# Causal rotary multi-head attention followed by a gated feed-forward with norms

A Trainium2 kernel in raw Bass, and a series of changes to it. Each change is traced through the code, then its result is given.

The attention part walks the heads in pairs, eight steps a head, with a `Fori` over pairs inside each batch and eight prologue steps under the head `(-1, 1)`, in which most of the weights are split and head 0 is projected. Most float32 operands are split into a high float32r part on the scalar engine and a low remainder on the vector engine or Pool, and most products are three matmuls on these parts. SP loads most of the inputs, saves the split weights to DRAM and swaps the halves of the rotary product by DMA into `swapped`; Pool adds the rotary sum and normalizes the probabilities. `plan_banks` fixes which PSUM bank each transpose, projection and score block uses, and semaphore counts that grow with the head number order the engines. Tensors freed by `pre.close()` share memory with tensors declared after it, and the feed-forward follows in a second block.

## The inputs

The reference program's inputs, by name, type and shape:

~~~text
L0_attn_x: float32 [4, 1024, 128]
L0_attn_w_aq: float32 [128, 8, 128]
L0_attn_w_ak: float32 [128, 8, 128]
L0_attn_w_av: float32 [128, 8, 128]
L0_attn_w_ao: float32 [8, 128, 128]
L0_ffn_w1_w: float32 [512, 128]
L0_ffn_w1_s: float32 [512]
L0_ffn_w2_w: float32 [512, 128]
L0_ffn_w2_s: float32 [512]
L0_ffn_h1_w: float32 [512, 512]
L0_ffn_h1_s: float32 [512]
L0_ffn_h2_w: float32 [512, 512]
L0_ffn_h2_s: float32 [512]
L0_ffn_w3_w: float32 [128, 512]
L0_ffn_w3_s: float32 [128]
~~~

## The kernel

This version passes the check below. Parts that the changes do not touch are left out, as marked.

~~~python
from contextlib import ExitStack
import concourse.bass as bass
import numpy as np
from concourse import mybir
F32 = mybir.dt.float32
F32R = mybir.dt.float32r
BF16 = mybir.dt.bfloat16
I32 = mybir.dt.int32
ACT = mybir.ActivationFunctionType
ALU = mybir.AluOpType
AX = mybir.AxisListType
B, T, M = 4, 1024, 128
H, D = 8, 128
HID = 512
P = 128
BANK = 512
HEADS = B * H
PAIRS_OF = H // 2
PAIRS = HEADS // 2
NI = T // P
CHUNKS = T // BANK
TOKENS = B * T
BLOCKS = TOKENS // P
HT = HID // P
EPS = 1e-5
FFN_AT = (0, HID, 2 * HID, (2 + HT) * HID, (2 + 2 * HT) * HID)
FFN_COLS = FFN_AT[4] + HT * M
SCORE_SCALE = 1.0 / D
MASKED = -1e30
QH, QL, KH, KL = range(4)
ROPE_TILES = [(0, 0), (1, 0), (0, 1), (1, 1)]
QK_STEP = (0, 0, 2, 2)
SUM_STEP = (2, 2, 4, 5)
HIGH_STEP = (3, 3, 5, 6)
LOW_STEP = (3, 4, 6, 7)
V_STEP = (4, 5, 6, 6)
PV0_PIECES = {6: range(0, 2), 7: range(2, 4)}
PV1_PIECES = {1: range(0, 2), 2: range(2, 4), 3: range(4, 8)}
ADD0_STEP, ADD1_STEP = 0, 4
LEND1 = (6, 7, 0)
LEND3 = (1, 2)
FILLS_OF = [1 if i < 4 else 2 for i in range(NI)]
FIRST_FILL = [sum(FILLS_OF[:i]) for i in range(NI)]
NT = sum(FILLS_OF)
NQK, NV = len(QK_STEP), len(V_STEP)
PV_BANK = 7
def plan_banks():
    uses = {}
    last = dict.fromkeys(range(PV_BANK), 0)
    for off in range(2):
        for s in range(NI):
            ib, tile_off = (s + 2) % NI, off + (s + 2) // NI
            first = 2 * (ib % 2)
            lent = [bank for bank, free in ((1, LEND1), (3, LEND3)) if s in free]
            after = ([("t", off, FIRST_FILL[s] + k) for k in range(FILLS_OF[s])]
                     + [("qk", off + 1, j) for j in range(NQK) if QK_STEP[j] == s]
                     + [("v", 0, c) for c in range(NV) if V_STEP[c] == NI * off + s])
            for use in [("s", tile_off, ib)] + after:
                if use[0] == "s":
                    uses[use] = [first, first + 1] if ib >= 4 else [first]
                else:
                    uses[use] = [min([4, 5, 6] + lent, key=lambda b: last[b])]
                for bank in uses[use]:
                    last[bank] = len(uses)
    return uses
USES = plan_banks()
ORDER = list(USES)
def build(nc, xT, x_tok, w_q, w_k, w_vT, w_o, rope, ident_in, mask_in, f1, f2, g1, g2, f3, scales, out):
    qk_split = nc.dram_tensor("qk_split", (H, P, 4, P), F32, kind="Internal").ap()
    v_split = nc.dram_tensor("v_split", (H // 2, P, 2, 2 * P), F32, kind="Internal").ap()
    ctx = ExitStack()
    with ctx:
        def sem(name):
            return ctx.enter_context(nc.semaphore(name))
        rT = ctx.enter_context(nc.sbuf_tensor("rT", [P, TOKENS], F32))
        ident = ctx.enter_context(nc.sbuf_tensor("ident", [P, P], F32))
        ffn_raw = ctx.enter_context(nc.sbuf_tensor("ffn_raw", [P, FFN_COLS], F32))
        ffn_loaded = sem("ffn_loaded")
        attn = ctx.enter_context(ExitStack())
        attention(nc, attn, sem, rT, ident, qk_split, v_split, xT, w_q, w_k, w_vT, w_o, rope, ident_in, mask_in,
                  ffn_raw, (f1, f2, g1, g2, f3), ffn_loaded)
        attn.close()
        feed_forward(nc, ctx, sem, rT, ident, ffn_raw, ffn_loaded, x_tok, scales, out)
def attention(nc, ctx, sem, rT, ident, qk_split, v_split, xT, w_q, w_k, w_vT, w_o, rope_in, ident_in, mask_in,
              ffn_raw, ffn_weights, ffn_loaded):
    def sb(name, shape, dt=F32, where=ctx):
        return where.enter_context(nc.sbuf_tensor(name, shape, dt))
    rope = sb("rope", [P, 2, T])
    ident_r = sb("ident_r", [P, P], F32R)
    mask_r = sb("mask_r", [P, P], F32R)
    w_stage = sb("w_stage", [P, 2, 4, P], F32R)
    wv_stage = sb("wv_stage", [P, 2, 2 * P], F32R)
    x_moving = sb("x_moving", [P, 2, 2, T], F32R)
    qk = sb("qk", [P, 2, 2, 2, T], F32R)
    by_sin = sb("by_sin", [P, NQK, BANK])
    by_cos = sb("by_cos", [P, NQK, BANK])
    swapped = sb("swapped", [P, NQK, BANK])
    pre = ExitStack()
    raw_first = sb("raw_first", [P, T], F32, pre)
# ... lines 100 to 102 left out
    mask_f = sb("mask_f", [P, P], F32, pre)
    warm = sb("warm", [P, 1], F32, pre)
    pre.close()
    raw_x = [raw_first[:]] + [ffn_raw[:, b * T:(b + 1) * T] for b in range(B - 1)]
    pT1 = sb("pT1", [P, 2, 8, BANK], F32R)
    vals = sb("vals", [P, 2, NI, 2, P], F32R)
    pT = [sb("pT0", [P, 2, 4, BANK], F32R), pT1]
    probs = sb("probs", [P, 4, T])
    neg_max = sb("neg_max", [P, 2 * NI])
    row_sum = sb("row_sum", [P, 2 * NI])
    inv_sum = sb("inv_sum", [P, 2 * NI])
    psum = ctx.enter_context(nc.psum_tensor("psum", [P, 8 * BANK], F32))
    score_ps = psum[:, :4 * BANK].rearrange("p (s h c) -> p s h c", s=2, h=2)
    pv_ps = psum[:, PV_BANK * BANK:]
    taken = {b for j in range(NQK) for b in USES["qk", 2, j]}
    vo_bank = 2
    assert not taken & {vo_bank, vo_bank + 1}
    vo_ps = psum[:, vo_bank * BANK:(vo_bank + 2) * BANK]
    weight_parts = ((slice(0, 2), w_stage), (slice(2, H), qk_parts))
    qk_loaded = [sem("qk_loaded0"), sem("qk_loaded1")]
    vo_loaded, masks_loaded, rope_loaded = sem("vo_loaded"), sem("masks_loaded"), [sem("rope_loaded0"), sem("rope_loaded1")]
    x_loaded = [sem(f"x_loaded{b}") for b in range(B)]
    qk_high, qk_low, x_high, x_low = sem("qk_w_high"), sem("qk_w_low"), sem("x_high"), sem("x_low")
    vo_ready, vo_high, vo_low = sem("vo_ready"), sem("vo_high"), sem("vo_low")
    w_saved, warm_zero = sem("w_saved"), sem("warm_zero")
    r_zero, masks_ready = sem("r_zero"), sem("masks_ready")
    W_SAVED = 16 * (len(weight_parts) + 2)
    scores_ready = (sem("scores_ready"), NI)
    max_ready = (sem("max_ready"), NI)
    exp_done = (sem("exp_done"), NI)
    inv_ready = (sem("inv_ready"), NI)
    probs_ready = (sem("probs_ready"), NI)
    t_filled = (sem("t_filled"), NT)
    t_high = (sem("t_high"), NT)
    t_low = (sem("t_low"), NT)
    qk_projected = (sem("qk_projected"), NQK)
    cos_done = (sem("cos_done"), 4)
    sin_done = (sem("sin_done"), 4)
    rope_done = (sem("rope_done"), 4)
    rope_high = (sem("rope_high"), 4)
    rope_low = (sem("rope_low"), 4)
    v_projected = (sem("v_projected"), NV)
    v_high = (sem("v_high"), NV)
    v_low = (sem("v_low"), NV)
    pv_done = (sem("pv_done"), CHUNKS)
    pv_added = (sem("pv_added"), CHUNKS)
    swap_done = [(sem(f"swap_done{j}"), 32) for j in range(NQK)]
    w_staged = [(sem("w_staged0"), 16), (sem("w_staged1"), 16)]
    wv_staged = sem("wv_staged")
    pool_passed = sem("pool_passed")
    def score_halves(ib):
        width = (ib + 1) * P
        return (1, width) if width <= BANK else (2, width // 2)
    def number(head):
        return 2 * head[0] + head[1]
    def step_on(head, by):
        return head[0], head[1] + by
    def parity(head):
        return head[1] % 2
    def exists(head):
        n = number(head)
        return not isinstance(n, int) or 0 <= n < HEADS
    def wait_for(eng, signal, head, nth):
        semaphore, each = signal
        if exists(head):
            eng.wait_ge(semaphore, each * number(head) + nth + 1)
    def wait_for_pair(eng, signal, pair, nth):
        if not isinstance(pair, int) or pair >= 0:
            eng.wait_ge(signal[0], signal[1] * pair + nth + 1)
    def wait_for_swap(eng, head, tile):
        if exists(head):
            eng.wait_ge(swap_done[tile][0], 32 * number(head) + 32)
    def earlier(head, nth, by, each):
        return step_on(head, (nth - by) // each), (nth - by) % each
    def run_pairs(eng, body):
        for s in range(NI):
            body((-1, 1), s, 0)
        for b in range(B):
            steps(b, 0, body)
            with eng.Fori(1, PAIRS_OF - (b == B - 1)) as hp:
                steps(b, hp, body)
        steps(B - 1, PAIRS_OF - 1, body)
        for s in range(NI):
            body((PAIRS, 0), s, B)
    def steps(b, hp, body):
        for off in range(2):
            for s in range(NI):
                body((PAIRS_OF * b + hp, off), s, b)
    def rope_tasks(head, s, steps):
        found = []
        for j in range(NQK):
            later, at = divmod(steps[j], NI)
            if at == s and exists(step_on(head, 1 - later)):
                found.append((step_on(head, 1 - later), j))
        return found
    def v_tasks(head, s):
        return [c for c in range(NV) if V_STEP[c] == NI * head[1] + s and exists(head)]
    def is_first(head):
        return isinstance(head[0], int) and number(head) == 0
    def before_first(head):
        return isinstance(head[0], int) and head[0] < 0
    def odd_of_batch(head, b):
        return isinstance(head[0], int) and number(head) == H * b + 1 and b < B - 1
    def pair_exists(pair):
        return not isinstance(pair, int) or 0 <= pair < PAIRS
    def bank(*use):
        return psum[:, USES[use][0] * BANK:(USES[use][0] + 1) * BANK]
    def wait_for_banks(pe, pair, *use):
        for b in USES[use]:
            at, back = ORDER.index(use), pair
            while True:
# ... lines 214 to 216 left out
                if isinstance(back, int) and back < -1:
                    break
                kind, off, nth = ORDER[at]
                if b not in USES[ORDER[at]] or not (pair_exists(back) if kind == "v" else exists((back, off))):
                    continue
                if kind == "v":
                    wait_for_pair(pe, v_low, back, nth)
                else:
                    signal = {"t": t_low, "qk": cos_done, "s": exp_done}[kind]
                    wait_for(pe, signal, (back, off), nth)
                break
    def split_products(out_ap, left, right, first, last):
        terms = ((0, 0), (0, 1), (1, 0))
        for i, (a, b) in enumerate(terms):
            ins = nc.tensor.matmul(out_ap, left[a], right[b], start=first and i == 0, stop=last and i == 2)
        return ins
    with nc.Block() as block:
        @block.sync
        def _(sp):
            first, rest = slice(0, 2 * P), slice(2 * P, H * P)
            sp.dma_start(raw_w[:, 0, first], w_q[:, first]).then_inc(qk_loaded[0], 16)
            sp.dma_start(raw_w[:, 1, first], w_k[:, first]).then_inc(qk_loaded[0], 16)
            sp.dma_start(rope[:, :, :BANK], rope_in[:, :, :BANK]).then_inc(rope_loaded[0], 16)
            sp.dma_start(mask_f[:], mask_in).then_inc(masks_loaded, 16)
            sp.dma_start(ident[:], ident_in).then_inc(masks_loaded, 16)
            sp.dma_start(rope[:, :, BANK:], rope_in[:, :, BANK:]).then_inc(rope_loaded[1], 16)
            sp.dma_start(raw_w[:, 2], w_vT).then_inc(vo_loaded, 16)
            sp.dma_start(raw_w[:, 3], w_o).then_inc(vo_loaded, 16)
            sp.dma_start(raw_w[:, 0, rest], w_q[:, rest]).then_inc(qk_loaded[1], 16)
            sp.dma_start(raw_w[:, 1, rest], w_k[:, rest]).then_inc(qk_loaded[1], 16)
            def save_weights():
                for nth, (heads, parts) in enumerate(weight_parts):
                    sp.wait_ge(qk_low, nth + 1)
                    sp.dma_start(qk_split[heads].rearrange("h p k d -> p h k d"),
                                 parts[:].bitcast(F32)).then_inc(w_saved, 16)
                sp.wait_ge(vo_low, 1)
                for part in range(2):
                    sp.dma_start(v_split[:, :, part].rearrange("h p d -> p h d"),
                                 v_parts[:, part].bitcast(F32).rearrange("p (h d) -> p h d", d=2 * P)).then_inc(
                                     w_saved, 16)
            def stage_pair(b, hp):
                pair = PAIRS_OF * b + hp
                dynamic = not isinstance(hp, int)
                first = isinstance(pair, int) and pair == 0
                def stage_for_values():
                    src = v_parts[:, :, :2 * P].bitcast(F32) if first else v_split[hp] if not dynamic else \
                        v_split[bass.ds(sp.snap(hp + 0), 1)].rearrange("o p k d -> p (o k) d")
                    wait_for_pair(sp, v_projected, pair - 1, NV - 1)
                    if first:
                        sp.wait_ge(vo_low, 1)
                    sp.dma_start(wv_stage[:].bitcast(F32), src).then_inc(wv_staged, 16)
                for q in range(2):
                    head = (pair, q)
                    src = qk_split[bass.ds(sp.snap(2 * hp + q), 1)].rearrange("o p k d -> p (o k) d") if dynamic else \
                        qk_split[2 * hp + q]
                    if not first:
                        wait_for(sp, qk_projected, step_on(head, -2), NQK - 1)
                        sp.dma_start(w_stage[:, q].bitcast(F32), src).then_inc(w_staged[q][0], 16)
                    if q == 0 and not first:
                        stage_for_values()
                    for j in range(NQK):
                        wait_for(sp, sin_done, head, j)
                        for lo, hi in ((0, 64), (64, 0)):
                            sp.dma_start(swapped[lo:lo + 64, j], by_sin[hi:hi + 64, j]).then_inc(
                                swap_done[j][0], 16)
                    if q == 0 and first:
                        save_weights()
                        stage_for_values()
            stage_pair(0, 0)
            for b in range(1, B):
                sp.dma_start(raw_x[b], xT[:, b * T:(b + 1) * T]).then_inc(x_loaded[b], 16)
            sp.wait_ge(w_saved, W_SAVED)
            with sp.Fori(1, PAIRS_OF) as hp:
                stage_pair(0, hp)
            for b in range(1, B):
                if b == B - 1:
                    sp.wait_ge(x_low, B)
                    for base, src in zip(FFN_AT, ffn_weights):
                        sp.dma_start(ffn_raw[:, base:base + src.shape[1]], src).then_inc(ffn_loaded, 16)
                stage_pair(b, 0)
# ... lines 297 to 299 left out
        def _(pe):
            def scores(head, ib):
                wait_for(pe, rope_low, head, 1 if ib < 4 else 3)
                pair, off = head if ("s", head[1], ib) in USES else (head[0] - 1, head[1] + 2)
                wait_for_banks(pe, pair, "s", off, ib)
                q, k = ([qk[:, parity(head), which, part] for part in range(2)] for which in range(2))
                halves, half = score_halves(ib)
                for h in range(halves):
                    dst = score_ps[:, ib % 2, h, :half]
                    left = [a[:, ib * P:(ib + 1) * P] for a in q]
                    right = [a[:, h * half:(h + 1) * half] for a in k]
                    nc.tensor.matmul(dst, left[0], right[0], start=True, stop=False)
                    if h == halves - 1:
                        nc.tensor.matmul(dst[:, half - P:], ident_r[:], mask_r[:], start=False, stop=False)
                    nc.tensor.matmul(dst, left[0], right[1], start=False, stop=False)
                    last = nc.tensor.matmul(dst, left[1], right[0], start=False, stop=True)
                last.then_inc(scores_ready[0], 1)
            def transpose_probs(head, ib):
                wait_for(pe, probs_ready, head, ib)
                for f in range(FILLS_OF[ib]):
                    nth = FIRST_FILL[ib] + f
                    wait_for_banks(pe, head[0], "t", head[1], nth)
                    for jb in range(4 * f, min(4 * f + 4, ib + 1)):
                        last = nc.tensor.transpose(bank("t", head[1], nth)[:, (jb % 4) * P:(jb % 4 + 1) * P],
                                                   probs[:, ib % 4, jb * P:(jb + 1) * P], ident[:])
                    last.then_inc(t_filled[0], 1)
            def project_qk(running, nth):
                head = step_on(running, 1)
                if nth == 0:
                    pe.wait_ge(w_staged[parity(head)][0], 16 * (head[0] + head[1] // 2) + 16)
                    pe.wait_ge(x_low, number(head) // H + 1)
                wait_for_banks(pe, running[0], "qk", head[1], nth)
                w = w_stage[:, parity(head)]
                which, c = ROPE_TILES[nth]
                batch_parity = number(head) // H % 2
                if isinstance(batch_parity, int):
                    x = x_moving[:, batch_parity].rearrange("p a t -> p (a t)")
# ... lines 337 to 342 left out
            def project_v(pair, b, nth):
                if nth == 0:
                    pe.wait_ge(wv_staged, 16 * pair + 16)
                wait_for_banks(pe, pair, "v", 0, nth)
                for i in range(2):
                    t0 = (2 * nth + i) * P
                    last = split_products(bank("v", 0, nth)[:, i * 2 * P:(i + 1) * 2 * P],
                                          [x_moving[:, b % 2, part, t0:t0 + P] for part in range(2)],
                                          (wv_stage[:, 0], wv_stage[:, 1]), True, True)
                last.then_inc(v_projected[0], 1)
            def attend(head, chunk, key_blocks):
                if key_blocks[0] == 0:
                    wait_for(pe, t_low, head, NT - 1 if chunk else 3)
# ... lines 356 to 360 left out
                    last = split_products(pv_ps[:, i0:], [vals[:, part, jb, parity(head)] for part in range(2)],
                                          [pT[chunk][:, part, jb, i0:] for part in range(2)],
                                          jb == 0, jb == 4 * chunk + 3)
                if key_blocks[-1] == 4 * chunk + 3:
                    last.then_inc(pv_done[0], 1)
            def step(head, s, b):
                ahead = step_on(head, (s + 2) // NI)
                if before_first(head) and s == 1:
                    pe.wait_ge(vo_loaded, 32)
                    for h in range(H):
                        last = nc.tensor.matmul(vo_ps[:, h * P:(h + 1) * P], raw_w[:, 2, h * P:(h + 1) * P],
                                                raw_w[:, 3, h * P:(h + 1) * P], start=True, stop=True)
                    last.then_inc(vo_ready, 1)
                if before_first(head) and s == NI - 2:
                    pe.wait_ge(masks_ready, 1)
                if before_first(head) and s == NI - 1:
                    pe.wait_ge(vo_low, 1)
                if exists(ahead):
                    scores(ahead, (s + 2) % NI)
                if exists(head):
                    transpose_probs(head, s)
                for target, j in rope_tasks(head, s, QK_STEP):
                    project_qk(step_on(target, -1), j)
                for c in v_tasks(head, s):
                    project_v(head[0], b, c)
                if s in PV0_PIECES and exists(head):
                    attend(head, 0, PV0_PIECES[s])
                if s in PV1_PIECES and exists(step_on(head, -1)):
                    attend(step_on(head, -1), 1, PV1_PIECES[s])
            run_pairs(pe, step)
        @block.scalar
        def _(act):
            act.dma_start(raw_x[0], xT[:, :T]).then_inc(x_loaded[0], 16)
            act.wait_ge(warm_zero, 1)
            nc.scalar.activation(warm[:], warm[:], ACT.Exp)
            def high_of_x(b):
                act.wait_ge(x_loaded[b], 16)
                if b >= 2:
                    act.wait_ge(v_projected[0], NV * PAIRS_OF * (b - 1))
                nc.scalar.activation(x_moving[:, b % 2, 0], raw_x[b], ACT.Copy).then_inc(x_high, 1)
            def high_of_weights(nth):
                act.wait_ge(qk_loaded[nth], 32)
                heads, parts = weight_parts[nth]
                raw_q, raw_k = (raw_w[:, i].rearrange("p (h d) -> p h d", h=H)[:, heads] for i in range(2))
                nc.scalar.activation(parts[:, :, QH], raw_q, ACT.Copy, scale=SCORE_SCALE).then_inc(qk_high, 1)
                nc.scalar.activation(parts[:, :, KH], raw_k, ACT.Copy).then_inc(qk_high, 1)
            high_of_x(0)
            high_of_weights(0)
            def exponentiate(head, ib):
                n = parity(head) * NI + ib
                wait_for(act, max_ready, head, ib)
                old_head, old = earlier(head, ib, 4, NI)
                wait_for(act, t_filled, old_head, FIRST_FILL[old] + FILLS_OF[old] - 1)
                width = (ib + 1) * P
                halves, half = score_halves(ib)
                nc.scalar.activation(probs[:, ib % 4, :width].rearrange("p (h c) -> p h c", h=halves),
                                     score_ps[:, ib % 2, :halves, :half], ACT.Exp,
                                     bias=neg_max[:, n:n + 1], accum_out=row_sum[:, n:n + 1]).then_inc(exp_done[0], 1)
            def transposed_high(head, ib):
                chunk = ib // 4
                if ib % 4 == 0:
                    wait_for(act, pv_done, step_on(head, -1), chunk)
                for f in range(FILLS_OF[ib]):
                    nth = FIRST_FILL[ib] + f
# ... lines 425 to 430 left out
            def roped_high(head, j):
                which, c = ROPE_TILES[j]
                wait_for(act, rope_done, head, j)
                if j == 0:
                    wait_for(act, scores_ready, step_on(head, -2), NI - 1)
                nc.scalar.activation(qk[:, parity(head), which, 0, c * BANK:(c + 1) * BANK], swapped[:, j],
                                     ACT.Copy).then_inc(rope_high[0], 1)
            def values_high(pair, nth):
                wait_for_pair(act, v_projected, pair, nth)
                if nth == 0:
                    wait_for(act, pv_done, (pair, -1), 1)
                nc.scalar.activation(vals[:, 0, 2 * nth:2 * nth + 2].rearrange("p j q m -> p (j q m)"),
                                     bank("v", 0, nth), ACT.Copy).then_inc(v_high[0], 1)
            def step(head, s, b):
                ahead = step_on(head, (s + 1) // NI)
                if before_first(head) and s == 1:
                    act.wait_ge(masks_loaded, 32)
                    nc.scalar.activation(ident_r[:], ident[:], ACT.Copy)
                    nc.scalar.activation(mask_r[:], mask_f[:], ACT.Copy).then_inc(masks_ready, 1)
                if before_first(head) and s == 2:
                    high_of_weights(1)
                if before_first(head) and s == 4:
                    act.wait_ge(vo_ready, 1)
                    nc.scalar.activation(v_parts[:, 0], vo_ps, ACT.Copy).then_inc(vo_high, 1)
                if odd_of_batch(head, b) and s == 5:
                    high_of_x(b + 1)
                if is_first(head) and s == 4:
                    act.wait_ge(w_saved, W_SAVED)
                    act.wait_ge(wv_staged, 16)
                if exists(ahead):
                    exponentiate(ahead, (s + 1) % NI)
                for target, j in rope_tasks(head, s, HIGH_STEP):
                    roped_high(target, j)
                if exists(head):
                    transposed_high(head, s)
                for c in v_tasks(head, s):
                    values_high(head[0], c)
            run_pairs(act, step)
        @block.vector
        def _(dve):
            def low_of_x(b):
                dve.wait_ge(x_high, b + 1)
                nc.vector.tensor_tensor(x_moving[:, b % 2, 1], raw_x[b], x_moving[:, b % 2, 0].bitcast(F32),
                                        ALU.subtract).then_inc(x_low, 1)
            def low_of_weights(nth):
                heads, parts = weight_parts[nth]
                dve.wait_ge(qk_high, 2 * nth + 1)
                raw_q, raw_k = (raw_w[:, i].rearrange("p (h d) -> p h d", h=H)[:, heads] for i in range(2))
                nc.vector.scalar_tensor_tensor(parts[:, :, QL], raw_q, SCORE_SCALE,
                                               parts[:, :, QH].bitcast(F32), ALU.mult, ALU.subtract)
                dve.wait_ge(qk_high, 2 * nth + 2)
                nc.vector.tensor_tensor(parts[:, :, KL], raw_k, parts[:, :, KH].bitcast(F32),
                                        ALU.subtract).then_inc(qk_low, 1)
                if nth == 0:
                    dve.wait_ge(qk_low, 1)
                    for buffer in range(2):
                        dve.sem_inc(w_staged[buffer][0], 16)
            low_of_x(0)
            low_of_weights(0)
            def negative_max(head, ib):
                n = parity(head) * NI + ib
                wait_for(dve, scores_ready, head, ib)
                halves, half = score_halves(ib)
                nc.vector.tensor_reduce(neg_max[:, n:n + 1], score_ps[:, ib % 2, :halves, :half], AX.XY, ALU.max,
                                        negate=True).then_inc(max_ready[0], 1)
            def inverse_sum(head, ib):
                n = parity(head) * NI + ib
                wait_for(dve, exp_done, head, ib)
                nc.vector.reciprocal(inv_sum[:, n:n + 1], row_sum[:, n:n + 1]).then_inc(inv_ready[0], 1)
# ... lines 500 to 510 left out
            def rope_products(head, j):
# ... lines 512 to 515 left out
                wait_for(dve, qk_projected, head, j)
                wait_for_swap(dve, step_on(head, -1), j)
                wait_for(dve, rope_low, step_on(head, -1), j)
                nc.vector.tensor_tensor(by_sin[:, j], projected, rope[:, 1, c * BANK:(c + 1) * BANK],
                                        ALU.mult).then_inc(sin_done[0], 1)
                nc.vector.tensor_tensor(by_cos[:, j], projected, rope[:, 0, c * BANK:(c + 1) * BANK],
                                        ALU.mult).then_inc(cos_done[0], 1)
            def values_low(pair, nth):
                high, low = (vals[:, part, 2 * nth:2 * nth + 2].rearrange("p j q m -> p (j q m)") for part in range(2))
                wait_for_pair(dve, v_high, pair, nth)
                nc.vector.tensor_tensor(low, bank("v", 0, nth), high.bitcast(F32),
                                        ALU.subtract).then_inc(v_low[0], 1)
            def add_head(head, chunk):
                if not exists(head):
                    return
                col = number(head) // H * T + chunk * BANK
                acc = rT[:, bass.ds(col, BANK)] if not isinstance(col, int) else rT[:, col:col + BANK]
                if is_first(head):
                    dve.wait_ge(r_zero, 1)
                wait_for(dve, pv_done, head, chunk)
                wait_for(dve, pv_added, *earlier(head, chunk, 2, CHUNKS))
                nc.vector.tensor_tensor(acc, pv_ps[:], acc, ALU.add).then_inc(pv_added[0], 1)
            def step(head, s, b):
                if before_first(head) and s == 3:
                    low_of_weights(1)
                if before_first(head) and s == 5:
                    dve.wait_ge(vo_high, 1)
                    nc.vector.tensor_tensor(v_parts[:, 1], vo_ps, v_parts[:, 0].bitcast(F32),
                                            ALU.subtract).then_inc(vo_low, 1)
                if odd_of_batch(head, b) and s == 5:
                    low_of_x(b + 1)
                if exists(step_on(head, (s + 1) // NI)):
                    inverse_sum(step_on(head, (s + 1) // NI), (s + 1) % NI)
                if exists(step_on(head, (s + 2) // NI)):
                    negative_max(step_on(head, (s + 2) // NI), (s + 2) % NI)
                if s == ADD0_STEP:
                    add_head(step_on(head, -1), 0)
                if s == ADD1_STEP:
                    add_head(step_on(head, -1), 1)
                if exists(head):
                    transposed_low(head, s)
                for target, j in rope_tasks(head, s, QK_STEP):
                    rope_products(target, j)
                for c in v_tasks(head, s):
                    values_low(head[0], c)
            run_pairs(dve, step)
        @block.gpsimd
        def _(pool):
            nc.gpsimd.memset(warm[:], 0.0).then_inc(warm_zero, 1)
            nc.gpsimd.memset(rT[:], 0.0).then_inc(r_zero, 1)
            def normalize(head, ib):
                n = parity(head) * NI + ib
                wait_for(pool, inv_ready, head, ib)
                pool.sem_inc(pool_passed, 1)
                p = probs[:, ib % 4, :(ib + 1) * P]
                nc.gpsimd.tensor_scalar(p, p, inv_sum[:, n:n + 1], 1.0, ALU.mult, ALU.mult).then_inc(probs_ready[0], 1)
            def rope_sum(head, j):
                wait_for_swap(pool, head, j)
                wait_for(pool, cos_done, head, j)
                nc.gpsimd.tensor_tensor(swapped[:, j], by_cos[:, j], swapped[:, j], ALU.add).then_inc(rope_done[0], 1)
            def roped_low(head, j):
                which, c = ROPE_TILES[j]
                high, low = (qk[:, parity(head), which, part, c * BANK:(c + 1) * BANK] for part in range(2))
                wait_for(pool, rope_high, head, j)
                nc.gpsimd.tensor_tensor(low, swapped[:, j], high.bitcast(F32), ALU.subtract).then_inc(rope_low[0], 1)
            def step(head, s, b):
                ahead = step_on(head, (s + 1) // NI)
                if exists(ahead):
                    normalize(ahead, (s + 1) % NI)
                for target, j in rope_tasks(head, s, SUM_STEP):
                    rope_sum(target, j)
                for target, j in rope_tasks(head, s, LOW_STEP):
                    roped_low(target, j)
            run_pairs(pool, step)
def feed_forward(nc, ctx, sem, rT, ident, raw, ffn_loaded, x_tok, scales_in, out):
    def sb(name, shape, dt=F32):
        return ctx.enter_context(nc.sbuf_tensor(name, shape, dt))
    TWO = TOKENS // (2 * BANK)
    PER = BANK // P
    F1, F2, G1, G2, F3 = FFN_AT
    S1, S2, SG1, SG2, S3 = 0, HT, 2 * HT, 3 * HT, 4 * HT
    RSQRT_STEPS = 3
    RSQRT_SEED = float(0x5F3759DF)
    LINKS = 6 + 3 * RSQRT_STEPS
# ... lines 600 to 613 left out
    ps = ctx.enter_context(nc.psum_tensor("ps", [P, 2, HT, BANK], F32))
# ... lines 615 to 625 left out
    def exists(two):
        return not isinstance(two, int) or 0 <= two < TWO
    def wait_for(eng, signal, two, nth):
        if exists(two):
            eng.wait_ge(signal[0], signal[1] * two + nth + 1)
    def run_all(body):
        def run(eng):
            body(-1)
            body(0)
            with eng.Fori(1, TWO - 1) as two:
                body(two)
            body(TWO - 1)
            body(TWO)
        return run
    def gate_ps(o, c, which):
        return ps[:, c, 2 * ((o + 1) % 2) + which]
    def w_at(base, part, k, o):
        return w[:, part, base + k + o:base + k + o + P]
    def chunk_of(tensor, two, c):
        if isinstance(two, int):
            return tensor[:, (2 * two + c) * BANK:(2 * two + c + 1) * BANK]
        return tensor[:, bass.ds((2 * two + c) * BANK, BANK)]
    y_flat = y[:].rearrange("p b m -> p (b m)")
    terms = ((0, 0), (0, 1), (1, 0))
    with nc.Block() as block:
# ... lines 651 to 655 left out
            def body(two):
                if exists(two - 1 if isinstance(two, int) else 0):
                    wait_for(sp, out_ready, two - 1, 0)
                    if isinstance(two, int):
                        rows = slice((two - 1) * 2 * PER, two * 2 * PER)
                    else:
                        rows = bass.ds((two - 1) * (2 * PER), 2 * PER)
                    sp.dma_start(out[:, rows], y[:, rows]).then_inc(stored, 16)
# ... lines 664 to 666 left out
        def _(pe):
            def turn_r(two, c):
                if isinstance(two, int) and two == 0:
                    src = rT[:, c * BANK:(c + 1) * BANK]
                else:
                    wait_for(pe, r_staged, two, c)
                    src = r_stage[:, c]
                for i in range(PER):
                    last = nc.tensor.transpose(ps[:, 0, c, i * P:(i + 1) * P], src[:, i * P:(i + 1) * P], ident[:])
                last.then_inc(r_turned[0], 1)
            def turn_y(two, c):
                wait_for(pe, y_ready, two, c)
                for i in range(PER):
                    last = nc.tensor.transpose(ps[:, 0, c, i * P:(i + 1) * P], y_norm[:, c, i], ident[:])
                last.then_inc(y_turned[0], 1)
            def gated_layer(two):
# ... lines 683 to 729 left out
            def turn_out(two, c):
                wait_for(pe, out_copied, two, c)
                for i in range(PER):
                    last = nc.tensor.transpose(ps[:, c, 1, i * P:(i + 1) * P], outT[:, c, i * P:(i + 1) * P], ident[:])
                last.then_inc(out_turned[0], 1)
            def ahead(two, turn, layer):
                if exists(two + 1 if isinstance(two, int) else 0):
                    for c in range(2):
                        if exists(two):
                            wait_for(pe, gelu_done, two, 2 * layer * HT + c)
                        elif turn is turn_y:
                            wait_for(pe, r_added, two + 1, c)
                        turn(two + 1, c)
# ... lines 743 to 760 left out
        def _(act):
            def body(two):
                def split_y():
                    if exists(two + 1 if isinstance(two, int) else 0):
                        for c in range(2):
                            wait_for(act, y_turned, two + 1, c)
                            nc.scalar.activation(yT[:, c, 0], ps[:, 0, c], ACT.Copy).then_inc(yT_high[0], 1)
                if not exists(two):
                    if two < 0:
                        act.wait_ge(ffn_loaded, 80)
# ... lines 771 to 775 left out
                def gated_high(nth):
                    o, c = divmod(nth, 2)
                    wait_for(act, value_done, two, nth)
                    if nth < 2:
                        wait_for(act, out_filled, two - 1, c)
                    nc.scalar.activation(hid[:, c, 0, 0, o], value[:, nth % 4], ACT.Copy).then_inc(hid_high[0], 1)
# ... lines 782 to 806 left out
        def _(pool):
            def body(two):
# ... lines 809 to 811 left out
                elif exists(nxt if isinstance(nxt, int) else 0):
                    for c in range(2):
                        wait_for(pool, r_turned, two, c)
                        nc.gpsimd.tensor_copy(r_stage[:, c], chunk_of(rT, nxt, c)).then_inc(r_staged[0], 1)
                if isinstance(two, int) and two < 0:
                    for i, (a, b) in enumerate(((F1, G1), (G1, G2), (G2, F3), (F3, FFN_COLS))):
# ... lines 818 to 827 left out
        def _(dve):
            def block_of(two, i):
                if isinstance(two, int):
                    return y[:, two * 2 * PER + i]
                return y[:, bass.ds(two * (2 * PER) + i, 1)].rearrange("p o m -> p (o m)")
            def norm_factors(which, two):
                t = norms[which]
                count = [0]
                def link(ins):
                    ins.then_inc(links[which][0], 1)
                    wait_for(dve, links[which], two, count[0])
                    count[0] += 1
# ... lines 840 to 854 left out
                link(nc.vector.scalar_tensor_tensor(t["shift"][:], t["mean_var"][:, :, 0], -1.0, rstd,
                                                    ALU.mult, ALU.mult))
                assert count[0] == LINKS
            def first_norm(two):
                if not exists(two if isinstance(two, int) else 0):
                    return
                t = norms[0]
# ... lines 862 to 874 left out
            def split_y(two):
                if exists(two if isinstance(two, int) else 0):
                    for c in range(2):
                        wait_for(dve, yT_high, two, c)
                        nc.vector.tensor_tensor(yT[:, c, 1], ps[:, 0, c], yT[:, c, 0].bitcast(F32),
                                                ALU.subtract).then_inc(yT_low[0], 1)
            def second_norm(two):
                if not exists(two if isinstance(two, int) else 0):
                    return
                t = norms[1]
                wait_for(dve, y_summed, two, 1)
                norm_factors(1, two)
                for i in range(2 * PER):
                    part = block_of(two, i)
                    last = nc.vector.tensor_scalar(part, part, t["rstd"][:, i:i + 1], t["shift"][:, i:i + 1],
                                                   ALU.mult, ALU.add)
                last.then_inc(out_ready[0], 1)
            def low(two, c, layer_parity, o, nth):
                wait_for(dve, hid_high, two, nth)
                nc.vector.tensor_tensor(hid[:, c, layer_parity, 1, o], value[:, nth % 4],
                                        hid[:, c, layer_parity, 0, o].bitcast(F32), ALU.subtract).then_inc(hid_low[0], 1)
            def body(two):
                if not exists(two):
                    if two < 0:
                        dve.wait_ge(first_loaded, 16)
# ... lines 900 to 934 left out
def kernel(**inputs):
    import concourse.bacc as bacc
    from concourse.bass_utils import run_bass_kernel_spmd
    def take(name):
        return np.asarray(inputs["L0_" + name])
    def c(a):
        return np.ascontiguousarray(a)
# ... lines 942 to 944 left out
    cos, sin = np.cos(angle), np.sin(angle)
    rope = np.stack([np.concatenate([cos, cos]), np.concatenate([sin, -sin])], axis=1).astype(np.float32)
    def by_tile(a, tiles):
        return a.T.reshape(tiles, P, -1).transpose(1, 0, 2).reshape(P, -1)
# ... lines 949 to 951 left out
    arrays = {
        "xT": c(x.T),
        "x_tok": c(x.reshape(BLOCKS, P, M).transpose(1, 0, 2)),
        "w_q": c(take("attn_w_aq").reshape(M, H * D)),
        "w_k": c(take("attn_w_ak").reshape(M, H * D)),
        "w_vT": c(take("attn_w_av").transpose(2, 1, 0).reshape(D, H * M)),
# ... lines 958 to 969 left out
    args = [nc.dram_tensor(n, a.shape, mybir.dt.from_np(a.dtype), kind="ExternalInput").ap() for n, a in arrays.items()]
    out = nc.dram_tensor("out", (P, BLOCKS, M), F32, kind="ExternalOutput").ap()
# ... lines 972 to 975 left out
~~~

## The check

Each version is built for the chip and then run in the instruction-level simulator with its race detector on. The run must end, and the outputs must be finite and agree with the reference within bounds. A version can fail by a data race (a PSUM bank conflict among them), a semaphore race, a deadlock, NaN or inf, wrong values, a read of memory that it has not written, or a refusal by the build. The simulator fills memory that was never written with NaN and refuses most reads of bytes that still belong to an earlier tile.

## Change 1, to the kernel above

~~~diff
--- before.py
+++ after.py
@@ -115,8 +115,7 @@
     score_ps = psum[:, :4 * BANK].rearrange("p (s h c) -> p s h c", s=2, h=2)
     pv_ps = psum[:, PV_BANK * BANK:]
     taken = {b for j in range(NQK) for b in USES["qk", 2, j]}
-    vo_bank = 2
-    assert not taken & {vo_bank, vo_bank + 1}
+    vo_bank = next(b for b in range(PV_BANK) if not taken & {b, b + 1})
     vo_ps = psum[:, vo_bank * BANK:(vo_bank + 2) * BANK]
     weight_parts = ((slice(0, 2), w_stage), (slice(2, H), qk_parts))
     qk_loaded = [sem("qk_loaded0"), sem("qk_loaded1")]
@@ -146,7 +145,7 @@
     v_low = (sem("v_low"), NV)
     pv_done = (sem("pv_done"), CHUNKS)
     pv_added = (sem("pv_added"), CHUNKS)
-    swap_done = [(sem(f"swap_done{j}"), 32) for j in range(NQK)]
+    swap_done = [(sem("swap_done0"), 64), (sem("swap_done1"), 64)]
     w_staged = [(sem("w_staged0"), 16), (sem("w_staged1"), 16)]
     wv_staged = sem("wv_staged")
     pool_passed = sem("pool_passed")
@@ -171,7 +170,7 @@
             eng.wait_ge(signal[0], signal[1] * pair + nth + 1)
     def wait_for_swap(eng, head, tile):
         if exists(head):
-            eng.wait_ge(swap_done[tile][0], 32 * number(head) + 32)
+            eng.wait_ge(swap_done[tile % 2][0], 64 * number(head) + 32 * (tile // 2 + 1))
     def earlier(head, nth, by, each):
         return step_on(head, (nth - by) // each), (nth - by) % each
     def run_pairs(eng, body):
@@ -278,7 +277,7 @@
                         wait_for(sp, sin_done, head, j)
                         for lo, hi in ((0, 64), (64, 0)):
                             sp.dma_start(swapped[lo:lo + 64, j], by_sin[hi:hi + 64, j]).then_inc(
-                                swap_done[j][0], 16)
+                                swap_done[j % 2][0], 16)
                     if q == 0 and first:
                         save_weights()
                         stage_for_values()
@@ -373,7 +372,6 @@
                     last.then_inc(vo_ready, 1)
                 if before_first(head) and s == NI - 2:
                     pe.wait_ge(masks_ready, 1)
-                if before_first(head) and s == NI - 1:
                     pe.wait_ge(vo_low, 1)
                 if exists(ahead):
                     scores(ahead, (s + 2) % NI)
@@ -447,11 +445,10 @@
                     act.wait_ge(masks_loaded, 32)
                     nc.scalar.activation(ident_r[:], ident[:], ACT.Copy)
                     nc.scalar.activation(mask_r[:], mask_f[:], ACT.Copy).then_inc(masks_ready, 1)
-                if before_first(head) and s == 2:
-                    high_of_weights(1)
                 if before_first(head) and s == 4:
                     act.wait_ge(vo_ready, 1)
                     nc.scalar.activation(v_parts[:, 0], vo_ps, ACT.Copy).then_inc(vo_high, 1)
+                    high_of_weights(1)
                 if odd_of_batch(head, b) and s == 5:
                     high_of_x(b + 1)
                 if is_first(head) and s == 4:
@@ -536,12 +533,11 @@
                 wait_for(dve, pv_added, *earlier(head, chunk, 2, CHUNKS))
                 nc.vector.tensor_tensor(acc, pv_ps[:], acc, ALU.add).then_inc(pv_added[0], 1)
             def step(head, s, b):
-                if before_first(head) and s == 3:
-                    low_of_weights(1)
                 if before_first(head) and s == 5:
                     dve.wait_ge(vo_high, 1)
                     nc.vector.tensor_tensor(v_parts[:, 1], vo_ps, v_parts[:, 0].bitcast(F32),
                                             ALU.subtract).then_inc(vo_low, 1)
+                    low_of_weights(1)
                 if odd_of_batch(head, b) and s == 5:
                     low_of_x(b + 1)
                 if exists(step_on(head, (s + 1) // NI)):
~~~

The change searches for `vo_bank`, counts the swaps on two semaphores instead of four, moves the second weight split behind the `v_parts` split, and waits for `vo_low` one step earlier. Two things are to be checked: whether each count in `wait_for_swap` proves that the named tile of `swapped` has landed, and whether every other use of the `vo_ps` banks is ordered against its readers.

For tile 0 of head 0, `rope_sum` waits for `64 * 0 + 32 * (0 // 2 + 1)` = 32 on `swap_done[0]`. That semaphore takes 16 from each half copy of tile 0 and, through `swap_done[j % 2]`, 16 from each half copy of tile 2. SP's gate between them in `stage_pair` is `wait_for(sp, sin_done, head, j)`. The multiply that raises `sin_done` reads `projected` and `rope`, not `swapped`, so it says nothing about tile 0's copies. The Trainium skill's page "DMA: Bandwidth & Descriptors" states that completion is not FIFO per issuing engine and that two DMAs in flight on one semaphore can fill each other's count. So increments from tile 0's copies and early ones from a half of tile 2 can make 32 while part of `swapped[64:128, 0]` is still old.

`USES["qk", 2, j]` gives banks 4, 1, 6, 4; the search rejects 0 and 1 and returns 2. `scores` first enters bank 2 at step 7, behind `vo_low` at step 6, so those banks hold. The swap count is the semaphore race.

Verdict: it fails with a semaphore race.

Result: the version failed with a semaphore race.

~~~text
SemaphoreRace: SP (I-69) increments semaphore 141:swap_done0 from 32 to 48 and is not ordered after Pool (I-9031)'s wait for it >= 32, which can be met by SP (I-63) (incremented it to 16), SP (I-64) (incremented it to 32) and also by SP (I-64) (incremented it to 32) and this update: on hardware the wait may pass after either.
~~~

## Change 2, to the kernel above

~~~diff
--- before.py
+++ after.py
@@ -115,8 +115,7 @@
     score_ps = psum[:, :4 * BANK].rearrange("p (s h c) -> p s h c", s=2, h=2)
     pv_ps = psum[:, PV_BANK * BANK:]
     taken = {b for j in range(NQK) for b in USES["qk", 2, j]}
-    vo_bank = 2
-    assert not taken & {vo_bank, vo_bank + 1}
+    vo_bank = next(b for b in range(PV_BANK) if not taken & {b, b + 1})
     vo_ps = psum[:, vo_bank * BANK:(vo_bank + 2) * BANK]
     weight_parts = ((slice(0, 2), w_stage), (slice(2, H), qk_parts))
     qk_loaded = [sem("qk_loaded0"), sem("qk_loaded1")]
@@ -373,7 +372,6 @@
                     last.then_inc(vo_ready, 1)
                 if before_first(head) and s == NI - 2:
                     pe.wait_ge(masks_ready, 1)
-                if before_first(head) and s == NI - 1:
                     pe.wait_ge(vo_low, 1)
                 if exists(ahead):
                     scores(ahead, (s + 2) % NI)
@@ -447,11 +445,10 @@
                     act.wait_ge(masks_loaded, 32)
                     nc.scalar.activation(ident_r[:], ident[:], ACT.Copy)
                     nc.scalar.activation(mask_r[:], mask_f[:], ACT.Copy).then_inc(masks_ready, 1)
-                if before_first(head) and s == 2:
-                    high_of_weights(1)
                 if before_first(head) and s == 4:
                     act.wait_ge(vo_ready, 1)
                     nc.scalar.activation(v_parts[:, 0], vo_ps, ACT.Copy).then_inc(vo_high, 1)
+                    high_of_weights(1)
                 if odd_of_batch(head, b) and s == 5:
                     high_of_x(b + 1)
                 if is_first(head) and s == 4:
@@ -536,12 +533,11 @@
                 wait_for(dve, pv_added, *earlier(head, chunk, 2, CHUNKS))
                 nc.vector.tensor_tensor(acc, pv_ps[:], acc, ALU.add).then_inc(pv_added[0], 1)
             def step(head, s, b):
-                if before_first(head) and s == 3:
-                    low_of_weights(1)
                 if before_first(head) and s == 5:
                     dve.wait_ge(vo_high, 1)
                     nc.vector.tensor_tensor(v_parts[:, 1], vo_ps, v_parts[:, 0].bitcast(F32),
                                             ALU.subtract).then_inc(vo_low, 1)
+                    low_of_weights(1)
                 if odd_of_batch(head, b) and s == 5:
                     low_of_x(b + 1)
                 if exists(step_on(head, (s + 1) // NI)):
~~~

The change computes `vo_bank` by a search, moves the second weight split behind the `v_parts` split on both engines, and waits for `vo_low` one step earlier. Two things are to be checked: whether `scores` and `project_qk` touch the chosen `vo_ps` banks only in order with their readers, and whether the waits on `qk_high`, `qk_low`, `vo_low` and `w_saved` can all be met in the new order.

`plan_banks` puts `("qk", 2, j)` in banks 4, 1, 6 and 4, so `taken` is {1, 4, 6}. The search rejects b = 0 and b = 1, whose pairs both contain bank 1, and stops at 2: `vo_ps` is banks 2 and 3. `project_qk` for head 0 uses only banks in `taken`. `scores` uses bank 0 at step 6 for `ib` 0 and enters bank 2 at step 7 for `ib` 1. The readers of `vo_ps` are the scalar copy at step 4 and the vector subtraction at step 5, which waits for `vo_high` and raises `vo_low`. The tensor engine takes `vo_low` at step 6, ahead of both score blocks.

The scalar engine at step 4 takes `vo_ready` from tensor step 1, raises `vo_high`, then `qk_high` 3 and 4. Vector step 5 raises `vo_low`, takes 3 and 4, and raises `qk_low` 2. SP issues four saves of 16, the last three behind that count, which make `W_SAVED` = 64; the scalar engine asks for that in head 0's step 4, ahead of its first writes of `vals` and `pT1` over the freed tensors. Head 0's projections come from tensor steps 0 and 2, so step 6 waits only on earlier steps and no circle closes.

Verdict: it passes the check.

Result: the version passed the check.

## Change 3, to the kernel above

~~~diff
--- before.py
+++ after.py
@@ -373,7 +373,6 @@
                     last.then_inc(vo_ready, 1)
                 if before_first(head) and s == NI - 2:
                     pe.wait_ge(masks_ready, 1)
-                if before_first(head) and s == NI - 1:
                     pe.wait_ge(vo_low, 1)
                 if exists(ahead):
                     scores(ahead, (s + 2) % NI)
@@ -447,11 +446,10 @@
                     act.wait_ge(masks_loaded, 32)
                     nc.scalar.activation(ident_r[:], ident[:], ACT.Copy)
                     nc.scalar.activation(mask_r[:], mask_f[:], ACT.Copy).then_inc(masks_ready, 1)
-                if before_first(head) and s == 2:
-                    high_of_weights(1)
                 if before_first(head) and s == 4:
                     act.wait_ge(vo_ready, 1)
                     nc.scalar.activation(v_parts[:, 0], vo_ps, ACT.Copy).then_inc(vo_high, 1)
+                    high_of_weights(1)
                 if odd_of_batch(head, b) and s == 5:
                     high_of_x(b + 1)
                 if is_first(head) and s == 4:
@@ -536,12 +534,11 @@
                 wait_for(dve, pv_added, *earlier(head, chunk, 2, CHUNKS))
                 nc.vector.tensor_tensor(acc, pv_ps[:], acc, ALU.add).then_inc(pv_added[0], 1)
             def step(head, s, b):
-                if before_first(head) and s == 3:
-                    low_of_weights(1)
                 if before_first(head) and s == 5:
                     dve.wait_ge(vo_high, 1)
                     nc.vector.tensor_tensor(v_parts[:, 1], vo_ps, v_parts[:, 0].bitcast(F32),
                                             ALU.subtract).then_inc(vo_low, 1)
+                    low_of_weights(1)
                 if odd_of_batch(head, b) and s == 5:
                     low_of_x(b + 1)
                 if exists(step_on(head, (s + 1) // NI)):
~~~

The change moves `high_of_weights(1)` and `low_of_weights(1)` behind the two halves of the `v_parts` split, and the tensor engine's wait for `vo_low` one step earlier. Two things are to be checked: whether the waits on `vo_low`, `qk_high` and `qk_low` form no cycle across the engines, and whether `save_weights` and later writers of the memory under `raw_w` and `qk_parts` stay ordered behind the moved calls.

Tensor step 1 raises `vo_ready`. Scalar step 4 takes it, raises `vo_high`, and then in the moved call waits for `qk_loaded[1]` 32, two loads that SP issues before `stage_pair(0, 0)`, and raises `qk_high` to 3 and 4. Vector step 5 takes `vo_high`, raises `vo_low`, takes 3 and 4, and raises `qk_low` to 2. Tensor step 6 takes `vo_low`. `QK_STEP` is `(0, 0, 2, 2)`, so the projections that scalar and vector steps up to 5 consume lie in tensor steps 0 and 2, and `negative_max` first needs scores at vector step 6. Every moved edge between steps runs from an earlier one to a later one.

`save_weights` copies `qk_parts` behind `qk_low` 2, which the last instruction of `low_of_weights(1)` raises after its own wait for `qk_high` 4. The `v_parts` copies follow `vo_low`. Four copies of 16 make `W_SAVED` = 64. The scalar engine waits for that in head 0's step 4, ahead of its first `values_high` and of `chunk` 1 in `transposed_high`, the uses of `vals` and `pT1` declared after `pre.close()`. `values_low` follows `v_high`. Both moved calls are finished by then.

Verdict: it passes the check.

Result: the version passed the check.

## Change 4, to the kernel above

~~~diff
--- before.py
+++ after.py
@@ -373,7 +373,6 @@
                     last.then_inc(vo_ready, 1)
                 if before_first(head) and s == NI - 2:
                     pe.wait_ge(masks_ready, 1)
-                if before_first(head) and s == NI - 1:
                     pe.wait_ge(vo_low, 1)
                 if exists(ahead):
                     scores(ahead, (s + 2) % NI)
@@ -542,6 +541,7 @@
                     dve.wait_ge(vo_high, 1)
                     nc.vector.tensor_tensor(v_parts[:, 1], vo_ps, v_parts[:, 0].bitcast(F32),
                                             ALU.subtract).then_inc(vo_low, 1)
+                    low_of_weights(1)
                 if odd_of_batch(head, b) and s == 5:
                     low_of_x(b + 1)
                 if exists(step_on(head, (s + 1) // NI)):
~~~

The change adds a call of `low_of_weights(1)` after the `v_parts` subtraction, keeping the one at step 3, and moves the tensor engine's wait for `vo_low` one step earlier. Two things are to be checked: whether the wait for `vo_low` at step `NI - 2` can always be met, and whether every write of `qk_parts` is ordered against the DMA in `save_weights` that reads it.

Tensor step 1 raises `vo_ready`, scalar step 4 takes it and raises `vo_high`, and vector step 5 takes that and raises `vo_low` ahead of the added call. The call at vector step 3 needs `qk_high` 3 and 4 from scalar step 2. `QK_STEP` places head 0's projections in tensor steps 0 and 2, so nothing on this path comes from tensor step 6, and its wait can be met.

`low_of_weights(1)` writes `QL` and `KL` of `qk_parts` at vector step 3 and again at step 5. The second call's waits for `qk_high` 3 and 4 were already met, and it waits for `qk_low` only where `nth == 0`. The remaining wait, `dve.wait_ge(vo_high, 1)`, reaches back through `roped_high` and `rope_done` 2 to `cos_done` 2, vector step 0. No wait covers step 3's `QL` write, so the second `QL` write races with it. `sp.wait_ge(qk_low, nth + 1)` is met by the first call, so the DMA's read is unordered too, but it follows step 3's writes, and the writes conflict first. Equal values are stored, so a chip would keep the same bytes.

Verdict: it fails with a data race.

Result: the version failed with a data race.

~~~text
RaceCondition: Single-core race (core 0)
WRITE(qk_parts) without proper synchronization with prior op WRITE(qk_parts) which is DVE instruction #12, but this WRITE is only synchronized with DVE instructions through #7.
Prior Instruction I-6765 : DVE TensorScalarPtr wait:S[qk_w_high]>=3 out=[dt.float32r@qk_parts_set+128:[[3072, 128], [512, 6], [1, 128]]] in=[dt.float32@raw_w_set+256:[[4096, 128], [1, 768]], 0.0078125, dt.float32@qk_parts_set:[[3072, 128], [512, 6], [1, 128]]] op0=AluOpType.mult reverse0=False op1=AluOpType.subtract reverse1=False apply_transpose=False is_tensor_scalar_addr=False is_scalar_tensor_tensor=True is_tensor_tensor_scan=False negate_second_output=False 
[cut]
~~~
